# A change to a kernel

A Trainium2 kernel in raw Bass. Each change is traced through the code before it is run; then its result is given, and at the end why.

## The inputs

From the reference program:

~~~python
kernel_name = 'mk_perceiver_d1_seqx_r4_73dd31'
~~~

The reference program's inputs, by name, type and shape:

~~~text
x: float32 [1, 128, 512]
ctx_2048: float32 [1, 12544, 512]
mask_BxS2_ff1: float32 [1, 12544]
L0_xattn_Wq: float32 [512, 512]
L0_xattn_bq: float32 [512]
L0_xattn_Wk: float32 [512, 512]
L0_xattn_bk: float32 [512]
L0_xattn_Wv: float32 [512, 512]
L0_xattn_bv: float32 [512]
L0_xattn_Wqf: float32 [64, 32]
L0_xattn_Wkf: float32 [64, 32]
L0_xattn_Wo: float32 [512, 512]
L0_xattn_bo: float32 [512]
L0_attn_w_qkv: float32 [1536, 512]
L0_attn_w_swiglu: float32 [4096, 512]
L0_attn_w_out: float32 [512, 2048]
L0_ffn_w_router: float32 [2, 512]
L0_ffn_w_fc: float32 [2, 2048, 512]
L0_ffn_w_proj: float32 [2, 512, 2048]
~~~

## The kernel

This version passes the check below. Parts that the changes do not touch are left out, as marked.

~~~python
import concourse.bass as bass
from concourse import mybir
from contextlib import ExitStack
P = 128
D = 512
KC = D // P
NH = 16
HD = D // NH
FD = 64
NF = NH * FD
S_CTX = 12544
HALF = 256
# ... lines 13 to 17 left out
NT = S_CTX // P
GRP = P // HD
GF = GRP * FD
NPAIR = NF // P
PAIR = 2 * HD
JOBS = 4
# ... lines 24 to 26 left out
DEN_EPS = 1e-8
# ... lines 28 to 43 left out
SUM = 3
# ... lines 45 to 51 left out
def perceiver_kernel(nc, x_in, ctx_in, mask_in, wq_in, bq_in, wk_in, bk_in, wv_in, bv_in, bdq_in, bdk_in,
                     bo_in, wo_in, wr_in, stream_in, ident_in, tri_in, out):
    f32, f32r = mybir.dt.float32, mybir.dt.float32r
    ALU, ACT, AX = mybir.AluOpType, mybir.ActivationFunctionType, mybir.AxisListType
    ctx = ExitStack()
    with ctx:
        def sb(name, shape, dt=f32, where=ctx):
            return where.enter_context(nc.sbuf_tensor(name, shape, dt))
        def sem(name):
            return ctx.enter_context(nc.semaphore(name))
# ... lines 62 to 66 left out
        ident = sb("ident", [P, P])
        mask = sb("mask", [P, NT])
        bias_cols = sb("bias_cols", [P, 2 * KC])
        qf_T = sb("qf_T", [P, NPAIR, P])
        ksum_acc = sb("ksum_acc", [P, NF])
        hid_T2 = [ksum_acc[:, i * D:(i + 1) * D].rearrange("p (k t) -> p k t", k=KC) for i in range(2)]
        stat = sb("stat", [P, 32])
# ... lines 74 to 82 stand in the diff
        phase = ExitStack()
        wk_hi = sb("wk_hi", [P, KC, KC, P], f32r, phase)
        wk_lo = sb("wk_lo", [P, KC, KC, P], f32r, phase)
# ... lines 86 to 91 left out
        keys_2 = sb("keys_2", [P, 2, NPAIR, CHUNK], f32r, phase)
        fb = sb("fb", [P, 2, 2, P], f32, phase)
        kf = sb("kf", [P, 2, NPAIR, P], f32, phase)
        kf_2 = sb("kf_2", [P, 2, NPAIR, 2, P], f32r, phase)
        v_2 = sb("v_2", [P, 2, NPAIR, 2, PAIR], f32r, phase)
        phase.close()
        scope = ExitStack()
        kv_parts = sb("kv_parts", [P, NPAIR, 2, P], f32, scope)
# ... lines 100 to 113 stand in the diff
        eq = sb("eq", [P, D])
        w_hi = [sb("w_hi0", [P, KC, D], f32r)]
        gate = sb("gate", [P, 2, D])
        hid = sb("hid", [P, 2, D])
        w_hi.append(sb("w_hi1", [P, KC, D], f32r))
        w_o = sb("w_o", [P, KC, SUM + 1 + D])
# ... lines 120 to 127 left out
        raw_slot(8)
        w_hi += [sb("w_hi3", [P, KC, D], f32r), sb("w_hi4", [P, KC, D], f32r)]
        raw_slot(9)
# ... lines 131 to 140 stand in the diff
                return w_o[:, :, SUM + 1:]
            r = slot_of(g)
            if r < SLOTS_EARLY:
# ... lines 144 to 149 left out
        wexp = kv_parts[:, 0:2, :, :].rearrange("p j x f -> p (j x f)")
        wval = kv_parts[:, 2:4, :, :].rearrange("p j x f -> p (j x f)")
        rcum = kv_parts[:, 4:6, :, :].rearrange("p j x f -> p (j x f)")
# ... lines 153 to 158 left out
        z0 = staged(3 * KC * D, D)
        z0_T = staged(3 * KC * D + D, D).rearrange("p (k t) -> p k t", k=KC)
        q_T = staged(3 * KC * D + 2 * D, D).rearrange("p (k t) -> p k t", k=KC)
# ... lines 162 to 172 stand in the diff
        k_ps, v_ps = [k_bank[:, :], v_bank[:, :]], [kv_bank[1], kv_bank[2]]
        turn_ps = [kv_bank[3], f_ps[1]]
        o_ps = [v_bank, kv_bank[1]]
# ... lines 176 to 182 stand in the diff
        ident_loaded = sem("ident_loaded")
        wk_loaded = [sem(f"wk_loaded{i}") for i in range(3)]
        ctxa_loaded = [sem("ctxa_loaded0"), sem("ctxa_loaded1")]
# ... lines 186 to 193 left out
        tail_small_loaded = sem("tail_small_loaded")
# ... lines 195 to 199 left out
        consts_set = sem("consts_set")
# ... lines 201 to 231 left out
        fsum_ready = sem("fsum_ready")
        kf_ready = sem("kf_ready")
        kf_hi_ready = sem("kf_hi_ready")
        kf_lo_ready = sem("kf_lo_ready")
        ksum_added = sem("ksum_added")
# ... lines 237 to 249 stand in the diff
        actT_ready = sem("actT_ready")
        o_done = sem("o_done")
        squares_ready = sem("squares_ready")
# ... lines 253 to 280 left out
        wk_parts = [slice(0, 1), slice(1, 2), slice(2, 4)]
        ctx0_parts = [(ctx_raw, slice(0, 2), 0), (ctx_raw, slice(2, 4), 0), (ctx_raw_b, slice(0, 2), HALF),
                      (ctx_raw_b, slice(2, 4), HALF)]
# ... lines 284 to 291 left out
        def low_half(eng, g, h):
            eng.wait_ge(w_hi_ready, 2 * SPLIT.index(g) + h + 1)
            ks = slice(2 * h, 2 * h + 2)
            return eng.tensor_tensor(low(g)[:, ks, :], raw(g)[:, ks, :], high(g)[:, ks, :].bitcast(f32),
                                     ALU.subtract)
        block = ctx.enter_context(nc.Block())
        @block.sync
        def _(sp):
# ... lines 300 to 307 left out
            sp.dma_start(ident[:, :], ident_in).then_inc(ident_loaded, 16)
# ... lines 309 to 326 left out
            sp.dma_start(sum_src[0].rearrange("p (k n) -> p k n", k=KC), wo_in).then_inc(sums_loaded, 16)
            sp.dma_start(sum_src[1].rearrange("p (h f) -> p h f", h=2),
                         stream_in[2 * GD[-1]:2 * GD[-1] + 2, :, :].rearrange("h p f -> p h f")).then_inc(sums_loaded, 16)
# ... lines 330 to 336 stand in the diff
            def load_group(g):
                sp.dma_start(raw(g).rearrange("p (h k) n -> p h (k n)", h=2),
                             stream_in[2 * g:2 * g + 2, :, :].rearrange("h p f -> p h f")).then_inc(slot_loaded[slot_of(g)], 16)
            sp.wait_ge(v_done, NT)
            sp.dma_start(w_o[:, :, SUM + 1:], wo_in).then_inc(wo_loaded, 16)
            sp.wait_ge(f_done, JOBS * NT)
            load_group(4)
            load_group(5)
            sp.wait_ge(kv_done, NT + 1)
            sp.wait_ge(ksumT_done, 1)
# ... lines 347 to 349 left out
            for h in range(2):
                sp.dma_start(w_o[:, 2 * h:2 * h + 2, SUM + 1:],
# ... lines 352 to 357 left out
            for b in range(2):
                cols = slice(b * D // 2, (b + 1) * D // 2)
                sp.wait_ge(out_ready, b + 1)
                sp.dma_start(out[0, :, cols], hid[:, 0, cols]).then_inc(out_stored, 16)
            sp.wait_ge(out_stored, 32)
# ... lines 363 to 369 stand in the diff
                pool.wait_ge(var_ready, n)
                pool.tensor_tensor(stat[:, col:col + m], stat[:, col:col + m],
                                   half[:, 0:1].to_broadcast([P, m]), ALU.pow).then_inc(rstd_ready, 1)
            def split_ctx_low(g, s, t, raw=ctx_raw):
                pool.wait_ge(ctx_hi_ready, g - TILES + 1)
                cols = slice(t * P, (t + 1) * P)
                pool.tensor_tensor(ctx_lo[:, s, :, cols], raw[:, :, t % 2 * P:(t % 2 + 1) * P],
# ... lines 377 to 383 stand in the diff
            def period(c, s, splits=TILES):
                n = TILES * c
                for t in range(TILES):
# ... lines 387 to 393 stand in the diff
                               wv_hi[:, KC // 2:KC, :].bitcast(f32), ALU.subtract).then_inc(wv_lo_ready, 1)
            for t in range(TILES):
                split_ctx_low(TILES + t, 1, t, (ctx_raw, ctx_raw_b)[t // 2])
            for t in range(TILES):
                split_ctx_low(2 * TILES + t, 0, t)
                add_features(t, t, first=t == 0)
            with pool.Fori(1, LAST - 3, 2) as c:
                period(c, 1)
                period(c + 1, 0)
            period(LAST - 3, 1)
# ... lines 404 to 420 stand in the diff
            for i in range(2):
                pool.wait_ge(squares_ready, i + 1)
                pool.tensor_tensor(stat[:, 10 + i:11 + i], stat[:, 10 + i:11 + i], rms_eps[:, :], ALU.add)\
# ... lines 424 to 427 left out
            pool.wait_ge(act_ready, 6)
            pool.tensor_scalar(stat[:, 17:18], stat[:, 8:9], 1.0, None, ALU.add).then_inc(z1_scale_ready, 1)
            pool.wait_ge(z1_scale_ready, 1)
            pool.tensor_scalar(x1[:, :], x1[:, :], stat[:, 17:18], stat[:, 16:17], ALU.mult, ALU.subtract)\
# ... lines 432 to 434 left out
        def _(act):
            for i in range(3):
                act.dma_start(wk_raw[:, wk_parts[i], :, :], wk_in[:, wk_parts[i], :, :]).then_inc(wk_loaded[i], 16)
            act.wait_ge(consts_set, 1)
            act.activation(stat[:, 31:32], half[:, :], ACT.Copy)
# ... lines 440 to 442 left out
            def split_tile_high(s, t, raw=ctx_raw):
                act.activation(ctx_hi[:, s, :, t * P:(t + 1) * P], raw[:, :, t % 2 * P:(t % 2 + 1) * P], ACT.Copy)\
                   .then_inc(ctx_hi_ready, 1)
            def keys_high(c, s, m, src, n):
                act.wait_ge(k_done, KC * c + m + 1)
                for h in range(2):
                    rows = slice(PAIR * h, PAIR * (h + 1))
                    act.activation(keys_2[rows, s, 2 * m + h, 0:n], src[rows, 0:n], ACT.Identity,
                                   bias=bias_cols[rows, KC + m:KC + m + 1]).then_inc(k_hi_ready, 1)
            def values_high(n, t, first, bank=v_bank):
                act.wait_ge(v_done, n + 1)
                if not first:
                    act.wait_ge(kv_done, n - 1)
                act.activation(v_2[:, t % 2, :, 0, :], bank[:, :].rearrange("p (j e) -> p j e", e=PAIR),
                               ACT.Copy).then_inc(v_hi_ready, 1)
            def features_share(n, i, first):
                job = JOBS * n + i
                act.wait_ge(f_done, job + 1)
                if not (first and i < 2):
                    act.wait_ge(fsum_ready, job - 1)
                act.activation(fb[:, i % 2, :, :], f_ps[i % 2][:, :].rearrange("p (j x f) -> p j x f", j=2, x=2)
                               [:, :, 1, :], ACT.Copy).then_inc(fb_ready, 1)
            def features_high(n, t):
                act.wait_ge(kf_ready, n + 1)
                act.activation(kf_2[:, t % 2, :, 0, :], kf[:, t % 2, :, :], ACT.Copy).then_inc(kf_hi_ready, 1)
            def features_high_half(t, b):
                act.wait_ge(kf_ready, NT - 1 if t == 0 else NT + b)
                js = slice(b * NPAIR // 2, (b + 1) * NPAIR // 2)
                act.activation(kf_2[:, t, js, 0, :], kf[:, t, js, :], ACT.Copy).then_inc(kf_hi_ready, 1)
            def tile(n, t, first=False, keys=(), splits=()):
                for i in range(2):
                    features_share(n, i, first and t == 0)
                if not (first and t == 0):
                    features_high(n - 1, t - 1)
                values_high(n, t, first)
# ... lines 478 to 483 left out
            def tile_before_last(n, t):
                features_high(n - 1, 1)
                for i in range(JOBS):
                    features_share(n, i, False)
                values_high(n, t, False)
            def tile_last(n, t):
# ... lines 490 to 495 left out
                values_high(n, t, False, k_bank)
                for b in range(2):
                    features_high_half(1, b)
            def qkv_high(i):
                g, k = BEFORE[i // KC], i % KC
                act.activation(high(g)[:, k, :], raw(g)[:, k, :], ACT.Copy).then_inc(qkv_hi_ready, 1)
            def period(c, s, splits=TILES, keys=CHUNK, pieces=0):
                n = TILES * c
                for t in range(TILES):
                    tile(n + t, t, keys=((c + 1, 1 - s, t, k_bank, keys),),
# ... lines 506 to 508 left out
            def split_wk_high(i):
                act.wait_ge(wk_loaded[i], 16)
                act.activation(wk_hi[:, wk_parts[i], :, :], wk_raw[:, wk_parts[i], :, :], ACT.Copy).then_inc(wk_hi_ready, 1)
            def split_ctx0_high(i):
                raw, ks, at = ctx0_parts[i]
                act.activation(ctx_hi[:, 0, ks, at:at + HALF], raw[:, ks, :], ACT.Copy).then_inc(ctx0_hi_ready, 1)
# ... lines 515 to 524 left out
            act.activation(bd[:, 0, :], bdk, ACT.Copy).then_inc(bd_hi_ready, 1)
            act.wait_ge(bias_loaded, 32)
            for m in range(KC):
                keys_high(0, 0, m, k_first[m], CHUNK)
                if m == 0:
                    act.wait_ge(wv_loaded, 16)
                    act.activation(wv_hi[:, :, :], wv_raw, ACT.Copy).then_inc(wv_hi_ready, 1)
# ... lines 532 to 538 left out
            for t in range(TILES):
                tile(t, t, first=t < 2, keys=((1, 1, t, k_bank, CHUNK),), splits=((4 + t // 2, 0, t),))
# ... lines 541 to 556 left out
            def weight_half(g, h):
                ks = slice(2 * h, 2 * h + 2)
                act.activation(high(g)[:, ks, :], raw(g)[:, ks, :], ACT.Copy).then_inc(w_hi_ready, 1)
            tile_before_last(NT - 2, 0)
            act.wait_ge(v_done, TILES * LAST)
# ... lines 562 to 583 stand in the diff
            for b in range(2):
                act.wait_ge(actT_done, b + 1)
                act.activation(act_T[:, 2 * b:2 * b + 2, :], turn_ps[b][:, 0:2 * P].rearrange("p (k t) -> p k t", k=2),
                               ACT.Copy).then_inc(actT_ready, 1)
            weight_high(GG[1])
            def turned_high(n):
                for b in range(2):
                    act.wait_ge(actT_done, 2 * n - 1 + b)
                    act.activation(act_hi[:, 2 * b:2 * b + 2, :], turn_ps[b][:, 0:2 * P].rearrange("p (k t) -> p k t", k=2),
                                   ACT.Copy).then_inc(act_hi_ready, 1)
            turned_high(2)
            act.wait_ge(kv_done, NT + 1)
            weight_high(GU[1])
            act.wait_ge(tail_small_loaded, 16 * 4)
            act.activation(wr_2[:, :, 0:2], w_router[:, :, :], ACT.Copy).then_inc(wr_hi_ready, 1)
            act.wait_ge(group_used, GK + 1)
            act.activation(eq[:, :], k_ps[1], ACT.Square, scale=D ** -0.5, accum_out=stat[:, 10:11])\
               .then_inc(squares_ready, 1)
# ... lines 602 to 608 stand in the diff
            act.wait_ge(group_used, GQ + 1)
            act.wait_ge(squares_ready, 1)
            act.activation(eq[:, :], k_ps[0], ACT.Square, scale=D ** -0.5, accum_out=stat[:, 11:12])\
# ... lines 612 to 619 left out
            def hidden_turned(n):
                act.wait_ge(hidT_done, n + 1)
                t = hid_hi[n % 2][:, :, :] if n in DOWNS else hid_T2[n % 2]
                act.activation(t, f_ps[n % 2][:, :].rearrange("p (k t) -> p k t", k=KC), ACT.Copy)\
# ... lines 624 to 640 left out
            def expert_high(n):
# ... lines 642 to 644 left out
                act.activation(gate[:, n % 2, :], k_ps[n % 2], ACT.Copy, scale=0.5)\
# ... lines 646 to 656 left out
        def _(pe):
# ... lines 658 to 661 left out
            def keys_0(m, b, first=False):
                cols = slice(b * HALF, (b + 1) * HALF)
                for k in range(KC):
                    if first and k % 2 == 0:
# ... lines 666 to 670 left out
            def keys(c, s, m, jobs, n=CHUNK, apart=False):
                pe.wait_ge(ctx_lo_ready, TILES * (c - 1) + n // P)
                pe.wait_ge(k_lo_ready, 2 * (KC * c + m))
                for k in range(KC):
                    last = three(k_bank[:, 0:n], wk_hi[:, m, k, :], wk_lo[:, m, k, :],
# ... lines 676 to 684 left out
            def value_step(n, s, t, k, bank=v_bank):
                last = three(bank[:, :], ctx_hi[:, s, k, t * P:(t + 1) * P], ctx_lo[:, s, k, t * P:(t + 1) * P],
# ... lines 687 to 695 left out
            def values_last(n, s, t, jobs):
# ... lines 697 to 699 left out
                for k in range(KC):
                    value_step(n, s, t, k, k_bank if t else v_bank)
                    feature_job(*jobs[k])
            def values_0(jobs):
# ... lines 704 to 710 left out
                for j in range(NPAIR):
                    last = pe.matmul(kv_bank[j // 4][:, (j % 4) * P:(j % 4 + 1) * P], bdq[:, (j % 2) * P:(j % 2 + 1) * P],
# ... lines 713 to 717 left out
            def feature_job(c, s, n, t, i, first=False):
                if t == 0:
                    pe.wait_ge(k_lo_ready, 2 * (KC * c + i + 1))
                if not (first and t == 0 and i < 2):
                    pe.wait_ge(fsum_ready, JOBS * n + i - 1)
                for j in (2 * i, 2 * i + 1):
                    last = pe.matmul(f_ps[i % 2][:, (j % 2) * 2 * P:(j % 2 + 1) * 2 * P],
# ... lines 725 to 727 left out
            def key_values(n, t, first=False):
                pe.wait_ge(v_lo_ready, n + 1)
                pe.wait_ge(kf_lo_ready, n + 1)
                for j in range(NPAIR):
                    last = key_value(j, t, first and j % 2 == 0, False)
                last.then_inc(kv_done, 1)
            def key_value(j, t, start, stop):
                return pe.matmul(kv_ps[:, j, :, :].rearrange("p x f -> p (x f)"),
# ... lines 736 to 746 stand in the diff
                    jobs = [(0, 0, t, t, i, True) for i in range(JOBS)]
                    if t == 0:
                        values_0(jobs)
# ... lines 750 to 755 left out
                    if t > 0:
                        key_values(t - 1, t + 1, first=t == 1)
            def period(c, s, n_keys=CHUNK):
                n = TILES * c
                for t in range(TILES):
                    jobs = [(c, s, n + t, t, i) for i in range(JOBS)]
# ... lines 762 to 764 left out
            def period_last(c, s):
                n = TILES * c
                for t in range(LAST_TILES):
# ... lines 768 to 792 stand in the diff
                              start=True, stop=True)
            def transposes(ps, src):
                for k in range(KC):
                    last = pe.transpose(ps[:, k * P:(k + 1) * P], src[:, k * P:(k + 1) * P], ident[:, :])
# ... lines 797 to 820 left out
            full = slice(0, D)
# ... lines 822 to 825 left out
            def turn_half(n, b, src):
                pe.wait_ge(act_ready, 2 * n - 1 + b)
                for k in (2 * b, 2 * b + 1):
                    last = pe.transpose(turn_ps[b][:, k % 2 * P:(k % 2 + 1) * P], src[:, k * P:(k + 1) * P], ident[:, :])
# ... lines 830 to 845 left out
            def two_halves(outs, x, w, done, ready, between, n, src):
                with_sum, rest = slice(SUM, SUM + 1 + D // 2), slice(SUM + 1 + D // 2, SUM + 1 + D)
# ... lines 848 to 857 left out
                product(outs[0][:, 0:1 + D // 2], with_sum, 3).then_inc(done[0], 1)
                for k in range(between is not None, KC - 1):
# ... lines 860 to 866 stand in the diff
                    pe.wait_ge(wk_lo_ready, m + 1)
                keys_0(m, 0, m == 0)
            for m in range(KC):
                keys_0(m, 1, m == 0)
                if m == 0:
                    pe.wait_ge(ident_loaded, 16)
                    pe.wait_ge(z0_ready, 2)
                    transposes(f_ps[0], z0).then_inc(z0T_done, 1)
            pe.wait_ge(z0T_ready, 1)
            pe.wait_ge(wq_loaded, 32)
            for m in range(KC):
                for k in range(KC):
                    last = pe.matmul(f_ps[1][:, m * P:(m + 1) * P], wq[:, k, m * P:(m + 1) * P],
# ... lines 880 to 885 left out
                period(c + 1, 0)
            period(LAST - 3, 1)
# ... lines 888 to 928 stand in the diff
            def key_sum(b):
                pe.wait_ge(expk_ready, b + 1)
                pe.matmul(key_sum_ps[b], tri[:, :], wexp[:, halves[b]], start=True, stop=True).then_inc(cum_done, 1)
            pe.wait_ge(tail_small_loaded, 16 * 4)
# ... lines 933 to 940 left out
            def weighted_sum(b):
                pe.wait_ge(wval_ready, b + 1)
                pe.matmul(sum_ps[b], tri[:, :], wval[:, halves[b]], start=True, stop=True).then_inc(cum_done, 1)
            for b, cols in enumerate(halves):
# ... lines 945 to 950 left out
            for _ in range(2):
                pe.matmul(kv_bank[3][:, 0:D // 2], ident[:, :], x_sb[:, 0:D // 2], start=True, stop=True)
            turn_half(3, 0, att)
            weighted_sum(1)
            def hidden_turn(n):
# ... lines 956 to 960 left out
                transposes(f_ps[n % 2], hid[:, n % 2, :]).then_inc(hidT_done, 1)
            def down_outs(last_one):
                return [(half_ps[b][:, 0:D // 2], halves[b]) for b in range(2)] if last_one else [(wide_ps, full)]
            def hidden_down(n, g, first, last_one):
# ... lines 965 to 967 left out
                for ps, cols in down_outs(last_one):
                    for k in range(KC):
                        last = pe.matmul(ps, hid_T2[n % 2][:, k, :], w[:, k, cols], start=(first or last_one) and k == 0,
                                         stop=(last_one or g in WIDE_LAST) and k == KC - 1)
                    if last_one and cols is halves[0]:
                        last.then_inc(half_done, 1)
                last.then_inc(group_used, 1)
            def hidden_down_split(n, g, first, last_one):
# ... lines 976 to 978 left out
                for ps, cols in down_outs(last_one):
                    for x, w, low_w in ((hid_hi, high(g), False), (hid_hi, low(g), True), (hid_lo, high(g), False)):
                        if x is hid_lo:
                            pe.wait_ge(hidT_lo_ready, i + 1)
                        for k in range(KC):
                            if low_w and k % 2 == 0:
                                wait_low(g, k // 2)
                            last = pe.matmul(ps, x[n % 2][:, k, :], w[:, k, cols],
                                             start=(first or last_one) and x is hid_hi and not low_w and k == 0,
                                             stop=(last_one or g in WIDE_LAST) and x is hid_lo and k == KC - 1)
                    if last_one and cols is halves[0]:
# ... lines 990 to 992 left out
            for n in range(nd + 1):
                if n < nd:
# ... lines 995 to 998 left out
                    else:
                        group_turning(GG[0], k_ps[0], 3, att)
# ... lines 1001 to 1033 left out
        def _(dve):
            links = [0]
            def link(ins):
                links[0] += 1
                ins.then_inc(chain, 1)
                dve.wait_ge(chain, links[0])
            def moments_of(src):
                link(dve.bn_stats(stat[:, 0:6], src))
                link(dve.bn_aggr(stat[:, 6:8], stat[:, 0:6]))
                dve.tensor_scalar(stat[:, 8:9], stat[:, 7:8], LN_EPS, None, ALU.add).then_inc(var_ready, 1)
            def normed(n, dst, src, ready):
                dve.wait_ge(rstd_ready, n)
                for cols in halves:
                    dve.tensor_scalar(dst[:, cols], src[:, cols], stat[:, 6:7], stat[:, 8:9],
                                      ALU.subtract, ALU.mult).then_inc(ready, 1)
            def keys_low(c, s, m, src, n):
                for h in range(2):
                    dve.wait_ge(k_hi_ready, 2 * (KC * c + m) + h + 1)
                    rows, other = slice(PAIR * h, PAIR * (h + 1)), slice(PAIR * (1 - h), PAIR * (2 - h))
                    dve.scalar_tensor_tensor(
                        out=keys_2[other, s, 2 * m + h, 0:n], in0=src[rows, 0:n],
                        scalar=bias_cols[rows, KC + m:KC + m + 1],
                        in1=keys_2[rows, s, 2 * m + h, 0:n].bitcast(f32), op0=ALU.add, op1=ALU.subtract)\
                       .then_inc(k_lo_ready, 1)
            def values_low(n, t, bank=v_bank):
                dve.wait_ge(v_hi_ready, n + 1)
                dve.tensor_tensor(v_2[:, t % 2, :, 1, :], bank[:, :].rearrange("p (j e) -> p j e", e=PAIR),
                                  v_2[:, t % 2, :, 0, :].bitcast(f32), ALU.subtract).then_inc(v_lo_ready, 1)
            def features_sum(n, t, i, first):
                if i == 0 and not first:
                    dve.wait_ge(ksum_added, n - 1)
                    dve.wait_ge(kf_lo_ready, n - 1)
                dve.wait_ge(fb_ready, JOBS * n + i + 1)
                dve.tensor_tensor(kf[:, t % 2, 2 * i:2 * i + 2, :],
                                  f_ps[i % 2][:, :].rearrange("p (j x f) -> p j x f", j=2, x=2)[:, :, 0, :],
                                  fb[:, i % 2, :, :], ALU.add).then_inc(fsum_ready, 1)
            def masked_features(n, t):
                dve.wait_ge(fsum_ready, JOBS * n + JOBS)
                dve.tensor_scalar(kf[:, t % 2, :, :], kf[:, t % 2, :, :], 0.0, mask[:, bass.ds(n, 1)], ALU.max,
                                  ALU.mult)\
                   .then_inc(kf_ready, 1)
            def features_low(n, t):
                dve.wait_ge(kf_hi_ready, n + 1)
                dve.tensor_tensor(kf_2[:, t % 2, :, 1, :], kf[:, t % 2, :, :], kf_2[:, t % 2, :, 0, :].bitcast(f32),
                                  ALU.subtract)\
                   .then_inc(kf_lo_ready, 1)
            def features_low_half(t, b):
                js = slice(b * NPAIR // 2, (b + 1) * NPAIR // 2)
                dve.wait_ge(kf_hi_ready, NT - 1 + 2 * t + b)
                dve.tensor_tensor(kf_2[:, t, js, 1, :], kf[:, t, js, :], kf_2[:, t, js, 0, :].bitcast(f32),
                                  ALU.subtract).then_inc(kf_lo_ready, 1)
            def masked_features_last(b):
                js = slice(b * NPAIR // 2, (b + 1) * NPAIR // 2)
                dve.wait_ge(fsum_ready, JOBS * (NT - 1) + 2 * b + 2)
                dve.tensor_scalar(kf[:, 1, js, :], kf[:, 1, js, :], 0.0, mask[:, NT - 1:NT], ALU.max, ALU.mult)\
                   .then_inc(kf_ready, 1)
            def tile(n, t, first=False, keys=()):
                features_sum(n, t, 0, first)
                features_sum(n, t, 1, False)
                if first and t == 0:
# ... lines 1094 to 1097 left out
                for i in range(2, JOBS):
# ... lines 1099 to 1105 left out
            def tile_before_last(n, t):
# ... lines 1107 to 1109 left out
                for i in range(2, JOBS):
# ... lines 1111 to 1113 left out
            def tile_last(n, t):
# ... lines 1115 to 1123 left out
                values_low(n, t, k_bank)
# ... lines 1125 to 1130 left out
            def row_sum(i, k):
                dve.tensor_reduce(row_sums[:, i, k:k + 1], sum_src[i][:, k * D:(k + 1) * D], AX.X, ALU.add)\
                   .then_inc(row_sums_ready, 1)
            def period(c, s, keys=CHUNK, pieces=0, sums=None):
                n = TILES * c
                for t in range(TILES):
# ... lines 1137 to 1141 left out
                    tile(n + t, t, keys=((c + 1, 1 - s, t, k_bank, keys),))
            def queries_out():
                for b in range(2):
                    dve.wait_ge(qf_done, b + 1)
                    dve.tensor_scalar(qf_T[:, 4 * b:4 * b + 4, :], kv_bank[b].rearrange("p (k t) -> p k t", k=4),
# ... lines 1147 to 1172 left out
            dve.tensor_copy(z0_T, f_ps[0][:, :].rearrange("p (k t) -> p k t", k=KC)).then_inc(z0T_ready, 1)
# ... lines 1174 to 1179 left out
            for m in range(KC):
                last = dve.tensor_scalar(q_T[:, m, :], f_ps[1][:, m * P:(m + 1) * P], bias_cols[:, m:m + 1],
                                         None, ALU.add)
# ... lines 1183 to 1185 left out
            for t in range(TILES):
                tile(t, t, first=t < 2, keys=((1, 1, t, k_bank, CHUNK),))
# ... lines 1188 to 1199 left out
            tile_before_last(NT - 2, 0)
            tile_last(NT - 1, 1)
            dve.wait_ge(kv_done, NT)
            dve.tensor_reduce(kv_parts[:, 0:4, 0, :], kv_ps[:, 0:4, :, :].rearrange("p j x f -> p j f x"), AX.X, ALU.add)\
               .then_inc(kv_left[0], 1)
            dve.wait_ge(tail_small_loaded, 16 * 4)
            link(dve.scalar_tensor_tensor(out=x1[:, :], in0=x_sb[:, :], scalar=1.0, in1=bo[:, :], op0=ALU.mult,
                                          op1=ALU.add, accum_out=stat[:, 14:15]))
# ... lines 1208 to 1228 stand in the diff
                                  act_hi[:, 2 * b:2 * b + 2, :].bitcast(f32), ALU.subtract).then_inc(actT_ready, 1)
            def centered(n, ps, waits, col):
                waits[0]()
                link(dve.tensor_scalar(stat[:, col:col + 1], ps[0][:, 0:1], stat[:, 14:15], -1.0 / D, ALU.add, ALU.mult))
                for b, cols in enumerate(halves):
                    if b == 1:
                        waits[1]()
                    dve.scalar_tensor_tensor(out=x1[:, cols], in0=ps[b][:, 1 - b:1 - b + D // 2],
                                             scalar=stat[:, col:col + 1], in1=x1[:, cols], op0=ALU.add, op1=ALU.add)\
                       .then_inc(act_ready, 1)
                    if b == 0:
                        dve.wait_ge(act_ready, 2 * n - 1)
                        dve.bn_stats(moments[:, 0, :], x1[:, cols])
                turned_low(n, 0)
                dve.wait_ge(act_ready, 2 * n)
                links[0] += 1
                dve.bn_stats(moments[:, 1, :], x1[:, halves[1]]).then_inc(chain, 1)
                turned_low(n, 1)
                dve.wait_ge(chain, links[0])
                link(dve.bn_aggr(stat[:, 6:8], moments[:, :, :].rearrange("p b s -> p (b s)")))
            low_pieces(0, 1)
            centered(2, o_ps, [lambda: dve.wait_ge(o_done, 1), lambda: dve.wait_ge(o_done, 2)], 16)
            dve.tensor_scalar(stat[:, 8:9], stat[:, 7:8], LN_EPS, None, ALU.add)
            link(dve.tensor_scalar(stat[:, 9:10], stat[:, 7:8], 1.0 + RMS_EPS, RMS_EPS * LN_EPS, ALU.mult, ALU.add))
            dve.tensor_scalar(rms_eps[:, :], stat[:, 9:10], RMS_EPS, None, ALU.mult).then_inc(var_ready, 1)
# ... lines 1254 to 1259 left out
            def value_product(b, sem_, count):
                cols = halves[b]
                dve.wait_ge(sem_, count)
                dve.scalar_tensor_tensor(out=wval[:, cols], in0=val_ps[b], scalar=stat[:, 9:10], in1=wexp[:, cols],
                                         op0=ALU.mult, op1=ALU.mult).then_inc(wval_ready, 1)
            def gated(b):
                link(dve.tensor_tensor(rcum[:, halves[b]], rcum[:, halves[b]], eq[:, halves[b]], ALU.mult))
            def attended(b):
                dve.wait_ge(cum_done, 3 + b)
                dve.tensor_tensor(att[:, halves[b]], sum_ps[b], rcum[:, halves[b]], ALU.mult).then_inc(act_ready, 1)
            def inverse(b):
                dve.wait_ge(rcum_ready, b + 1)
                link(dve.reciprocal(rcum[:, halves[b]], rcum[:, halves[b]]))
# ... lines 1273 to 1285 left out
            def hidden_low(n):
                dve.wait_ge(hidT_ready, n + 1)
                dve.tensor_tensor(hid_lo[n % 2][:, :, :], f_ps[n % 2][:, :].rearrange("p (k t) -> p k t", k=KC),
# ... lines 1289 to 1291 left out
            for n in range(nd):
# ... lines 1293 to 1295 left out
                link(dve.tensor_tensor(e, k_ps[n % 2], e, ALU.mult))
# ... lines 1297 to 1299 left out
                dve.tensor_tensor(hid[:, n % 2, :], v_ps[n % 2], e, ALU.mult).then_inc(hid_ready, 1)
# ... lines 1301 to 1303 left out
            def wide_added(g, **kw):
                dve.wait_ge(group_used, g + 1)
                link(dve.scalar_tensor_tensor(out=x1[:, :], in0=wide_ps, scalar=1.0, in1=x1[:, :], op0=ALU.mult,
                                              op1=ALU.add, **kw))
# ... lines 1308 to 1310 left out
            dve.tensor_scalar(stat[:, 8:9], stat[:, 7:8], LN_EPS, None, ALU.add).then_inc(var_ready, 1)
# ... lines 1312 to 1314 left out
            dve.tensor_tensor(stat[:, 13:14], stat[:, 8:9], stat[:, 8:9], ALU.mult)
            link(dve.tensor_scalar(logit[:, 0:2], v_ps[0][:, 0:2], stat[:, 8:9], None, ALU.mult))
            link(dve.scalar_tensor_tensor(out=logit[:, 0:2], in0=v_ps[0][:, 2:4], scalar=stat[:, 8:9], in1=logit[:, 0:2],
                                          op0=ALU.mult, op1=ALU.add))
            link(dve.tensor_reduce(logit[:, 2:3], logit[:, 0:2], AX.X, ALU.max))
            dve.tensor_scalar(logit[:, 2:3], logit[:, 2:3], -1.0, None, ALU.mult).then_inc(logit_neg_ready, 1)
            dve.wait_ge(expl_ready, 1)
            link(dve.tensor_reduce(logit[:, 5:6], logit[:, 3:5], AX.X, ALU.add))
            link(dve.reciprocal(logit[:, 5:6], logit[:, 5:6]))
            link(dve.tensor_scalar(logit[:, 3:5], logit[:, 3:5], logit[:, 5:6], stat[:, 13:14], ALU.mult, ALU.mult))
            link(dve.tensor_tensor(logit[:, 6:7], logit[:, 3:4], logit[:, 4:5], ALU.is_ge))
            link(dve.tensor_scalar(logit[:, 7:8], logit[:, 6:7], -1.0, 1.0, ALU.mult, ALU.add))
            link(dve.tensor_tensor(logit[:, 6:8], logit[:, 6:8], logit[:, 3:5], ALU.mult))
            for n in range(2 * nd):
# ... lines 1329 to 1331 left out
                link(dve.tensor_tensor(h, k_ps[n % 2], h, ALU.max))
                dve.scalar_tensor_tensor(out=hid[:, n % 2, :], in0=h, scalar=logit[:, 6 + e:7 + e], in1=h,
                                         op0=ALU.mult, op1=ALU.mult).then_inc(hid_ready, 1)
# ... lines 1335 to 1339 left out
            for b, cols in enumerate(halves):
# ... lines 1341 to 1344 left out
                dve.scalar_tensor_tensor(out=hid[:, 0, cols], in0=half_ps[b][:, 0:D // 2], scalar=stat[:, 18:19],
                                         in1=x1[:, cols], op0=ALU.subtract, op1=ALU.add).then_inc(out_ready, 1)
def kernel(**inputs):
# ... lines 1348 to 1354 left out
    def blocks(w, heads):
        b = np.zeros((HD * heads, FD * heads), w.dtype)
        for h in range(heads):
            b[HD * h:HD * (h + 1), FD * h:FD * (h + 1)] = w.T
# ... lines 1359 to 1397 left out
~~~

## The check

Each version is built for the chip and then run in the instruction-level simulator with its race detector on. The run must end, and the outputs must be finite and agree with the reference within bounds. A version can fail by a data race, a semaphore race, a deadlock, NaN or inf, wrong values, a read of memory that it has not written, or a refusal by the build. The simulator fills memory that was never written with NaN and refuses most reads of bytes that still belong to an earlier tile. The race detector takes semaphore waits and drains, with what follows from them, as order. Queue order serves between TensorE's matmuls and transposes, except in the row-tile case below; on another engine it does not order a compute instruction's write after an earlier compute instruction's read, whatever the distance. It also counts as data races, when nothing orders them, two engines on one PSUM bank and 32-partition quadrant, reads included; two matmuls from different row tiles of one tiling mode into one bank and quadrant; and two Pool instructions in which different Q7 cores both read or both write the same 16 partitions, the cores being counted from each operand's start partition. A wait on an engine's compute instruction covers its earlier compute instructions. Most reads of SBUF or PSUM bytes last written under another tensor's name are refused, padding included.

## Change 1, to the kernel above

~~~diff
--- before.py
+++ after.py
@@ -74,9 +74,7 @@
         moments = sb("moments", [P, 2, 6])
         half = sb("half", [P, 1])
         rms_eps = sb("rms_eps", [P, 1])
-        ones = sb("ones", [P, PAIR])
         row_sums = sb("row_sums", [P, 2, KC])
-        den = sb("den", [P, NH])
         rden = sb("rden", [P, NH])
         logit = sb("logit", [P, 8])
         w_router = sb("w_router", [P, KC, 2])
@@ -100,14 +98,13 @@
         scope.close()
         hid_hi = [sb(f"hid_hi{i}", [P, KC, P], f32r) for i in range(2)]
         hid_lo = [sb(f"hid_lo{i}", [P, KC, P], f32r) for i in range(2)]
-        kv_k = sb("kv_k", [P, NPAIR, PAIR])
-        ksum_k = sb("ksum_k", [P, NPAIR, PAIR])
-        bv = sb("bv", [P, D])
+        read_k = sb("read_k", [P, NPAIR, 2, PAIR])
+        ones_bv = sb("ones_bv", [P, 1 + NPAIR, PAIR])
         bo = sb("bo", [P, D])
         tri = sb("tri", [P, P])
         att = sb("att", [P, D])
         wr_2 = sb("wr_2", [P, KC, 4], f32r)
-        spare = sb("spare", [P, 368 - KC * (SUM + 1)])
+        spare = sb("spare", [P, 368 - PAIR - KC * (SUM + 1)])
         act_hi = sb("act_hi", [P, KC, P], f32r)
         act_lo = sb("act_lo", [P, KC, P], f32r)
         x1 = sb("x1", [P, D])
@@ -131,10 +128,9 @@
         w_hi += [sb(f"w_hi{i}", [P, KC, D], f32r) for i in (5, 6, 7)]
         raw_slot(10)
         halves = [slice(0, D // 2), slice(D // 2, D)]
-        def by_head(a):
-            return a.rearrange("p (h e) -> p h e", e=HD)
         def per_head(a, b):
-            return a[:, b * NH // 2:(b + 1) * NH // 2].unsqueeze(2).to_broadcast([P, NH // 2, HD])
+            return a[:, b * NH // 2:(b + 1) * NH // 2].rearrange("p (j h) -> p j h", h=2).unsqueeze(3)\
+                .to_broadcast([P, NPAIR // 2, 2, HD])
         act_T = hid[:, 1, :].rearrange("p (k t) -> p k t", k=KC)
         def raw(g):
             if g == GD[-1]:
@@ -162,11 +158,8 @@
         bdq = staged(3 * KC * D + 3 * D, GF)
         bdk = staged(3 * KC * D + 3 * D + GF, P)
         sum_src = [early[:, i * KC * D:(i + 1) * KC * D] for i in range(2)]
-        def bank(name):
-            return ctx.enter_context(nc.psum_tensor(name, [P, 512], f32))
-        k_bank = bank("k_bank")
-        v_bank = bank("v_bank")
-        f_ps = [bank("f_ps0"), bank("f_ps1")]
+        side_ps = ctx.enter_context(nc.psum_tensor("side_ps", [P, NPAIR, 2 * P], f32))
+        v_bank, *f_ps, k_bank = [side_ps[:, 2 * b:2 * b + 2, :].rearrange("p a c -> p (a c)") for b in range(4)]
         kv_ps = ctx.enter_context(nc.psum_tensor("kv_ps", [P, NPAIR, 2, P], f32))
         kv_bank = [kv_ps[:, 2 * b:2 * b + 2, :, :].rearrange("p a b c -> p (a b c)") for b in range(4)]
         k_first = [k_bank, v_bank, kv_bank[2], kv_bank[3]]
@@ -176,7 +169,8 @@
         val_ps = [kv_bank[1][:, 0:D // 2], kv_bank[2][:, 0:D // 2]]
         sum_ps = [f_ps[1][:, 0:D // 2], kv_bank[0][:, 0:D // 2]]
         key_sum_ps = [f_ps[0][:, 0:D // 2], v_bank[:, 0:D // 2]]
-        num_ps, den_ps = kv_bank[0:2], [v_bank[:, :], kv_bank[2]]
+        read_ps = kv_bank[0:2]
+        sum_cols, turn_cols = slice(0, 2 * PAIR), slice(PAIR, PAIR + P)
         wide_ps = kv_bank[0]
         half_ps = [kv_bank[3], kv_bank[1]]
         x_loaded = sem("x_loaded")
@@ -237,13 +231,10 @@
         kv_done = sem("kv_done")
         ksumT_done = sem("ksumT_done")
         kv_left = [sem("kv_left0"), sem("kv_left1")]
-        den_left = sem("den_left")
-        bv_den_ready = sem("bv_den_ready")
         kvT_done = sem("kvT_done")
         kv_k_ready = [sem("kv_k_ready0"), sem("kv_k_ready1")]
         kv_zero = sem("kv_zero")
         ksum_ready = sem("ksum_ready")
-        den_done = sem("den_done")
         num_done = sem("num_done")
         act_ready = sem("act_ready")
         actT_done = sem("actT_done")
@@ -330,7 +321,8 @@
             with sp.Fori(4 + NPIECE, NH_CTX) as h:
                 load_half(h)
             sp.wait_ge(k_done, KC * (LAST + 1))
-            sp.dma_start(bv[:, :], bv_in).then_inc(tail_small_loaded, 16)
+            sp.dma_start(ones_bv[:, 1:1 + NPAIR, :], bv_in.rearrange("p (j e) -> p j e", e=PAIR))\
+              .then_inc(tail_small_loaded, 16)
             sp.dma_start(bo[:, :], bo_in).then_inc(tail_small_loaded, 16)
             sp.dma_start(tri[:, :], tri_in).then_inc(tail_small_loaded, 16)
             sp.dma_start(w_router[:, :, :], wr_in).then_inc(tail_small_loaded, 16)
@@ -363,7 +355,6 @@
         @block.gpsimd
         def _(pool):
             pool.memset(half[:, :], -0.5).then_inc(consts_set, 1)
-            pool.memset(ones[:, :], 1.0).then_inc(consts_set, 1)
             pool.memset(ksum_acc[:, :], 0.0).then_inc(consts_set, 1)
             pool.memset(stat[:, 20:21], CUM_EPS).then_inc(consts_set, 1)
             def rstd(n, col, m):
@@ -377,7 +368,7 @@
                                    ctx_hi[:, s, :, cols].bitcast(f32), ALU.subtract).then_inc(ctx_lo_ready, 1)
             def add_features(n, t, first=False):
                 pool.wait_ge(kf_ready, n + 1)
-                pool.wait_ge(consts_set, 3) if first else pool.wait_ge(ksum_added, n)
+                pool.wait_ge(consts_set, 2) if first else pool.wait_ge(ksum_added, n)
                 pool.tensor_tensor(ksum_acc[:, :].rearrange("p (j f) -> p j f", f=P),
                                    ksum_acc[:, :].rearrange("p (j f) -> p j f", f=P), kf[:, t % 2, :, :], ALU.add)\
                     .then_inc(ksum_added, 1)
@@ -387,7 +378,7 @@
                     if t < splits:
                         split_ctx_low(n + 2 * TILES + t, s, t)
                     add_features(n + t, t)
-            pool.wait_ge(consts_set, 3)
+            pool.wait_ge(consts_set, 2)
             rstd(1, 8, 1)
             pool.wait_ge(wv_hi_ready, 1)
             pool.tensor_tensor(wv_lo[:, KC // 2:KC, :], wv_raw[:, KC // 2:KC, :],
@@ -404,17 +395,12 @@
             period(LAST - 2, 0, splits=LAST_TILES)
             period(LAST - 1, 1, splits=0)
             pool.wait_ge(k_done, KC * (LAST + 1))
-            pool.memset(kv_k[:, :, :], 0.0).then_inc(kv_zero, 1)
-            pool.memset(ksum_k[:, :, :], 0.0).then_inc(kv_zero, 1)
+            pool.memset(ones_bv[:, 0, :], 1.0).then_inc(kv_zero, 1)
+            pool.memset(read_k[:, :, :, :], 0.0).then_inc(kv_zero, 1)
             add_features(NT - 2, 0)
             pool.wait_ge(row_sums_ready, 2 * KC)
             pool.wait_ge(v_done, NT)
             pool.tensor_copy(w_o[:, :, SUM], row_sums[:, 0, :]).then_inc(sums_placed, 1)
-            pool.wait_ge(tail_small_loaded, 16 * 4)
-            for b, cols in enumerate(halves):
-                pool.wait_ge(den_left, b + 1)
-                pool.tensor_tensor(by_head(att[:, cols]), by_head(bv[:, cols]), per_head(den, b), ALU.mult)\
-                    .then_inc(bv_den_ready, 1)
             pool.wait_ge(o_done, 2)
             pool.tensor_copy(w_o[:, :, SUM], row_sums[:, 1, :]).then_inc(sums_placed, 1)
             rstd(2, 8, 2)
@@ -562,22 +548,16 @@
             weight_half(GG[0], 0)
             tile_last(NT - 1, 1)
             weight_half(GG[0], 1)
+            act.wait_ge(kv_done, NT + 1)
+            for b in (2, 3):
+                act.activation(kv_parts[:, 2 * b:2 * b + 2, :, :], kv_ps[:, 2 * b:2 * b + 2, :, :], ACT.Copy)\
+                   .then_inc(kv_left[1], 1)
             act.wait_ge(ksumT_done, 1)
             act.wait_ge(kv_zero, 2)
             for h in range(2):
                 rows, cols = slice(FD * h, FD * (h + 1)), slice(HD * h, HD * (h + 1))
-                last = act.activation(ksum_k[rows, :, cols],
-                                      v_bank[rows, :].rearrange("p (j e) -> p j e", e=PAIR)[:, :, cols], ACT.Copy)
+                last = act.activation(read_k[rows, :, 1, cols], side_ps[rows, :, cols], ACT.Copy)
             last.then_inc(ksum_ready, 1)
-            act.wait_ge(kv_done, NT + 1)
-            for b in (2, 3):
-                act.activation(kv_parts[:, 2 * b:2 * b + 2, :, :], kv_ps[:, 2 * b:2 * b + 2, :, :], ACT.Copy)\
-                   .then_inc(kv_left[1], 1)
-            for b in range(2):
-                act.wait_ge(den_done, b + 1)
-                act.activation(den[:, b * NH // 2:(b + 1) * NH // 2],
-                               den_ps[b][:, 0:D // 2].rearrange("p (h e) -> p h e", e=HD)[:, :, 0], ACT.Copy)\
-                   .then_inc(den_left, 1)
             act.wait_ge(v_done, NT)
             act.wait_ge(f_done, JOBS * NT)
             weight_high(GU[0])
@@ -602,7 +582,7 @@
             act.wait_ge(rms_ready, 1)
             for cols in halves:
                 act.activation(wexp[:, cols], k_ps[1][:, cols], ACT.Exp, scale=stat[:, 10:11]).then_inc(expk_ready, 1)
-            act.wait_ge(consts_set, 4)
+            act.wait_ge(consts_set, 3)
             for b, cols in enumerate(halves):
                 act.wait_ge(cum_done, 1 + b)
                 act.activation(rcum[:, cols], key_sum_ps[b], ACT.Identity, bias=stat[:, 20:21]).then_inc(rcum_ready, 1)
@@ -736,11 +716,12 @@
                                  v_2[:, t % 2, j, :, :].rearrange("p x e -> p (x e)"),
                                  kf_2[:, t % 2, j, :, :].rearrange("p x f -> p (x f)"),
                                  start=start, stop=stop, skip_group_check=True)
-            def feature_sums(part, b):
-                for j in range(b * NPAIR // 2, (b + 1) * NPAIR // 2):
-                    last = pe.matmul(v_bank[:, j * PAIR:(j + 1) * PAIR],
-                                     kf[:, 1, j, :] if part else ksum_acc[:, j * P:(j + 1) * P], ones[:, :],
-                                     start=part == 0 and j == 0, stop=part == 1, skip_group_check=True)
+            def feature_sums(part, js):
+                for j in js:
+                    last = pe.matmul(side_ps[:, j, sum_cols].rearrange("p (x e) -> p x e", e=PAIR),
+                                     kf[:, 1, j, :] if part else ksum_acc[:, j * P:(j + 1) * P],
+                                     ones_bv[:, 0:j + 2:j + 1, :], start=part == 0 and j % 2 == 0, stop=False,
+                                     skip_group_check=True)
                 return last
             def period_0():
                 for t in range(TILES):
@@ -768,25 +749,31 @@
                     values_last(n + t, s, t, [(c, s, n + t, t, i) for i in range(JOBS)])
                     if t == 0:
                         key_values(n - 1, 1)
+                def key_values_half(t, b, stop):
+                    pe.wait_ge(kf_lo_ready, NT - 1 + 2 * t + b)
+                    for j in range(b * NPAIR // 2, (b + 1) * NPAIR // 2):
+                        last = key_value(j, t, False, stop)
+                    return last
                 pe.wait_ge(ksum_added, NT - 1)
-                for b in range(2):
-                    feature_sums(0, b)
+                pe.wait_ge(kv_zero, 1)
+                pe.wait_ge(tail_small_loaded, 16 * 4)
                 pe.wait_ge(v_lo_ready, NT - 1)
-                for b in range(2):
-                    pe.wait_ge(kf_lo_ready, NT - 1 + b)
-                    for j in range(b * NPAIR // 2, (b + 1) * NPAIR // 2):
-                        last = key_value(j, 0, False, False)
-                last.then_inc(kv_done, 1)
-                for b in range(2):
-                    pe.wait_ge(kf_ready, NT + b)
-                    last = feature_sums(1, b)
-                last.then_inc(ksumT_done, 1)
+                feature_sums(0, (0, 1))
+                key_values_half(0, 0, False)
+                pe.wait_ge(fsum_ready, JOBS * NT - 1)
+                feature_sums(0, (2, 3))
+                key_values_half(0, 1, False).then_inc(kv_done, 1)
+                pe.wait_ge(fsum_ready, JOBS * NT)
+                feature_sums(0, (4, 5))
+                pe.wait_ge(kf_ready, NT)
+                feature_sums(1, range(4))
+                pe.wait_ge(kf_ready, NT + 1)
+                feature_sums(1, (4, 5))
                 pe.wait_ge(v_lo_ready, NT)
                 for b in range(2):
-                    pe.wait_ge(kf_lo_ready, NT + 1 + b)
-                    for j in range(b * NPAIR // 2, (b + 1) * NPAIR // 2):
-                        last = key_value(j, 1, False, True)
-                    last.then_inc(kv_done, 1)
+                    key_values_half(1, b, True).then_inc(kv_done, 1)
+                feature_sums(0, (6, 7))
+                feature_sums(1, (6, 7)).then_inc(ksumT_done, 1)
             def keep_warm(n, by=None, of=None):
                 for _ in range(n):
                     pe.matmul(k_bank[:, :], ident[:, :] if by is None else by, x_sb[:, :] if of is None else of,
@@ -860,7 +847,7 @@
                     product(outs[1][:, 0:D // 2], rest, k)
                 turn_half(n, 0, src)
                 product(outs[1][:, 0:D // 2], rest, KC - 1).then_inc(done[1], 1)
-            pe.wait_ge(consts_set, 3)
+            pe.wait_ge(consts_set, 2)
             keep_warm(3, ksum_acc[:, 0:P], ksum_acc[:, 0:D])
             for m in range(KC):
                 if m < 3:
@@ -888,41 +875,32 @@
             period(LAST - 2, 0)
             period(LAST - 1, 1, HALF)
             period_last(LAST, 0)
-            def denominators(js):
-                for j in js:
-                    last = pe.matmul(den_ps[j // 4][:, j % 4 * PAIR:(j % 4 + 1) * PAIR], qf_T[:, j, :], ksum_k[:, j, :],
-                                     start=True, stop=True)
-                return last
-            def turned_pairs(b, js, xs):
+            def turned_pairs(js, xs):
                 for j in js:
                     for x in range(xs):
-                        last = pe.matmul(f_ps[b][:, (j % 4) * P:(j % 4 + 1) * P], kv_parts[:, j, x, :], ident[:, :],
-                                         is_transpose=True, start=x == 0, stop=x == xs - 1, skip_group_check=True)
+                        last = pe.matmul(side_ps[:, j, turn_cols], kv_parts[:, j, x, :], ident[:, :],
+                                         is_transpose=True, start=False, stop=x == xs - 1, skip_group_check=True)
                 return last
-            def numerators(b):
+            def read_out(b):
                 pe.wait_ge(kv_k_ready[b], 1)
                 for j in range(4 * b, 4 * b + 4):
-                    last = pe.matmul(num_ps[b][:, j % 4 * PAIR:(j % 4 + 1) * PAIR], qf_T[:, j, :], kv_k[:, j, :],
-                                     start=True, stop=True)
+                    last = pe.matmul(read_ps[b][:, j % 4 * P:(j % 4 + 1) * P], qf_T[:, j, :],
+                                     read_k[:, j, :, :].rearrange("p x e -> p (x e)"), start=True, stop=True)
                 last.then_inc(num_done, 1)
-            pe.wait_ge(ksum_ready, 1)
-            denominators(range(3))
             pe.wait_ge(kv_left[0], 1)
-            turned_pairs(0, range(4), 1).then_inc(kvT_done, 1)
+            turned_pairs(range(4), 1).then_inc(kvT_done, 1)
             for part in range(2):
                 pe.wait_ge(kv_left[1], part + 1)
-                last = turned_pairs(1, (4 + 2 * part, 5 + 2 * part), 2)
+                last = turned_pairs((4 + 2 * part, 5 + 2 * part), 2)
             last.then_inc(kvT_done, 1)
-            denominators(range(3, 4)).then_inc(den_done, 1)
-            denominators(range(4, NPAIR)).then_inc(den_done, 1)
-            numerators(0)
-            numerators(1)
+            pe.wait_ge(ksum_ready, 1)
+            read_out(0)
+            read_out(1)
             def attention_ready(b):
                 pe.wait_ge(actT_ready, b + 1)
             turn_half(1, 0, att)
             pe.wait_ge(wo_loaded, 16)
             pe.wait_ge(sums_placed, 1)
-            pe.wait_ge(den_left, 2)
             two_halves(o_ps, act_T, w_o, [o_done, o_done], attention_ready,
                        lambda: turn_half(1, 1, att), 2, x1)
             group_turning(GK, k_ps[1], 2, x1)
@@ -1208,21 +1186,20 @@
             dve.wait_ge(kv_zero, 2)
             for b in range(2):
                 dve.wait_ge(kvT_done, b + 1)
-                parts = f_ps[b][:, :].rearrange("p (j x e) -> p j e x", j=4, x=2)
+                parts = side_ps[:, 4 * b:4 * b + 4, turn_cols].rearrange("p j (x e) -> p j e x", x=2)
                 for h in range(2):
                     rows, cols = slice(FD * h, FD * (h + 1)), slice(HD * h, HD * (h + 1))
-                    last = dve.tensor_reduce(kv_k[rows, 4 * b:4 * b + 4, cols], parts[rows, :, cols, :], AX.X, ALU.add)
+                    last = dve.tensor_reduce(read_k[rows, 4 * b:4 * b + 4, 0, cols], parts[rows, :, cols, :], AX.X, ALU.add)
                 last.then_inc(kv_k_ready[b], 1)
             for b, cols in enumerate(halves):
                 hs = slice(b * NH // 2, (b + 1) * NH // 2)
-                dve.wait_ge(den_left, b + 1)
-                link(dve.tensor_scalar(rden[:, hs], den[:, hs], DEN_EPS, None, ALU.add))
+                read = read_ps[b].rearrange("p (j x h e) -> p x j h e", x=2, h=2, e=HD)
+                dve.wait_ge(num_done, b + 1)
+                link(dve.tensor_scalar(rden[:, hs].rearrange("p (j h) -> p j h", h=2), read[:, 1, :, :, 0], DEN_EPS, None,
+                                       ALU.add))
                 link(dve.reciprocal(rden[:, hs], rden[:, hs]))
-                dve.wait_ge(bv_den_ready, b + 1)
-                dve.wait_ge(num_done, b + 1)
-                link(dve.tensor_tensor(att[:, cols], num_ps[b][:, 0:D // 2], att[:, cols], ALU.add))
-                dve.tensor_tensor(by_head(att[:, cols]), by_head(att[:, cols]), per_head(rden, b), ALU.mult)\
-                   .then_inc(act_ready, 1)
+                dve.tensor_tensor(att[:, cols].rearrange("p (j h e) -> p j h e", h=2, e=HD), read[:, 0, :, :, :],
+                                  per_head(rden, b), ALU.mult).then_inc(act_ready, 1)
             def turned_low(n, b):
                 dve.wait_ge(act_hi_ready, 2 * (n - 2) + b + 1)
                 dve.tensor_tensor(act_lo[:, 2 * b:2 * b + 2, :], turn_ps[b][:, 0:2 * P].rearrange("p (k t) -> p k t", k=2),
~~~

### Trace

1. Hunks in order.
- `ones`, `den` removed.
- `kv_k`, `ksum_k` become `read_k` [P,8,2,64]; `bv` becomes `ones_bv` [P,9,64]; `spare` loses PAIR.
- `per_head` becomes 4-D.
- Four banks become `side_ps` [P,8,256]: `v_bank` bank 0, `f_ps[0]` bank 1, `f_ps[1]` bank 2, `k_bank` bank 3. Pair j sits in bank j//2.
- `read_ps = kv_bank[0:2]`; `sum_cols` 0:128; `turn_cols` 64:192.
- `den_left`, `bv_den_ready`, `den_done` removed.
- SP loads bv into `ones_bv[:, 1:9]`.
- Pool drops one memset; `consts_set` waits 3 to 2 (twice); `kv_zero` memsets retargeted; the bv·den product goes.
- ACT copies `kv_parts` first, then `side_ps[rows, :, cols]` into `read_k[..., 1, cols]`; `consts_set` 4 to 3.
- PE: `feature_sums` rewritten, `period_last` reordered, `consts_set` 3 to 2, `turned_pairs` accumulates into `side_ps`, `read_out` added, `den_left` wait dropped.
- DVE reduces `side_ps[..., turn_cols]` into `read_k[..., 0, cols]` and reads `read_ps`.

2. Space and `consts_set`. In fp32 columns: `ones_bv` 576 replaces `bv` 512, `spare` gives back 64, `read_k` 1024 equals 512+512. The total does not grow. PSUM stays at 4+4 banks. Increments are now `half`=1, `ksum_acc`=2, `stat[20]`=3, and the waits 2, 2, 3, 2 name the same writers as before.

3. Writers before first read. `ones_bv[:, 0]` is written by the Pool memset (`kv_zero` 1) and rows 1..8 by the DMA. PE waits `kv_zero, 1` and `tail_small_loaded, 64` before `feature_sums(0, (0, 1))`. The slice `0:j + 2:j + 1` picks rows 0 and j+1: rows 0,1 for j=0, rows 0,8 for j=7, in bounds. `read_k` is zeroed (`kv_zero` 2) before the ACT and DVE writes, both of which wait for 2.

4. Are the banks free for `feature_sums`?
- j=0,1, bank 0: the last readers are `values_high` and `values_low` of tile NT-2; `v_lo_ready, NT - 1` covers both.
- j=2,3, bank 1 (`f_ps[0]`): the last job there is i=2 of tile 97, job index 390, whose sum brings `fsum_ready` to 391 = JOBS·NT-1. That is the wait.
- j=4,5, bank 2: job 391, wait 392.
- j=6,7, bank 3: tile NT-1 values sit in `k_bank`; `v_lo_ready, NT` precedes them.
All four close.

5. Written-bits. `start=part == 0 and j % 2 == 0` clears a bank at its even pair; the odd pair overwrites on clear bits in columns 256:384. Part 1 adds. `turned_pairs` with `start=False` adds onto 64:128 (ksum·bv) and overwrites 128:192, whose bits are clear; x=1 then adds on both. Output partitions are features, columns 64:128 hold the high value part plus ksum·bv, and 128:192 the low part. DVE sums x over `turn_cols`, so the numerator is qf·(kv + ksum·bv), the same as num + bv·den. The arithmetic holds.

6. Values of `kv_done`. Before `period_last`'s tail it stands at NT-2+... : `key_values(n - 1, 1)` with n=96 is tile 95, giving 96 = NT-2. `key_values_half(0, 1, False)` gives NT-1, half (1,0) gives NT, half (1,1) gives NT+1. This agrees with `dve.wait_ge(kv_done, NT)` before reading pairs 0:4 and the ACT wait NT+1 for pairs 4:8.

7. The ACT read of `side_ps` against the PE transposes. ACT waits `kv_done, NT + 1`, copies b=2 (`kv_left[1]`=1) and b=3 (`kv_left[1]`=2), waits `ksumT_done, 1` and `kv_zero, 2`, then issues two activations reading `side_ps[rows, :, cols]`. The middle index is all eight pairs, so all four banks: h=0 reads partitions 0:64, columns 0:32; h=1 partitions 64:128, columns 32:64. It then raises `ksum_ready`.
PE after `ksumT_done`: `pe.wait_ge(kv_left[0], 1)`, then `turned_pairs(range(4), 1)` writes `side_ps[:, j, 64:192]` on all 128 partitions of banks 0 and 1. `kv_left[0]` comes from a DVE reduce that waited only `kv_done, NT`; it says nothing of the ACT read. Next `pe.wait_ge(kv_left[1], part + 1)` admits writes to bank 2, then bank 3. Those increments come from the ACT copies issued before the `side_ps` read, and a wait covers only earlier instructions. `pe.wait_ge(ksum_ready, 1)` now stands after all `turned_pairs`; the removed code had it first, and the transposes went to `f_ps` while ACT read `v_bank`.
Is ACT ordered after the transposes instead? Its waits are `ksumT_done` (raised before them) and `kv_zero`; `kvT_done` is not waited on by ACT. The diff context prints both sequences without gaps from `period_last(LAST, 0)` to `read_out`. The columns are disjoint (0:64 against 64:192), but the Trainium skill, "PSUM — Partial Sum Buffer", states that a different address in the same bank and quadrant still collides, and the check counts it. A TensorE write and a ScalarE read of banks 0 to 3 have no order in either direction: a data race.

8. DVE reduce against the same ACT read. DVE waits `kv_zero, 2` and `kvT_done, b + 1`, then reads `side_ps[:, 4b:4b+4, turn_cols]`, rows 0:64 and 64:128. `kvT_done` 1 follows `kv_left[0]` only, and 2 follows `kv_left[1]`. Neither follows `ksum_ready`. VectorE and ScalarE reads of one bank and quadrant are unordered, a second conflict of the same kind. DVE b=0 (banks 0,1) against PE pairs 4..7 (banks 2,3) is disjoint.

9. `read_out` writes `kv_bank[0]` and `[1]`, last read by the DVE reduce behind `kv_left[0]`, which PE has waited for. It waits `ksum_ready` and `kv_k_ready[b]`. DVE b=0 reads bank 0 after `num_done` 1 while PE writes bank 1. Each DVE instruction has at most one PSUM input, and `read[:, 0]` has three free dims. This is ordered.

10. Removed waits. `den_left, 2` guarded `v_bank` for `o_ps[0]`; its ACT read is now covered by `ksum_ready` and its DVE read by `kv_k_ready`. `o_ps[1]` is `kv_bank[1]`, read by DVE for b=1 until `act_ready` 2; `turn_half(1, 1, att)` waits for 2, but its place inside `two_halves` is in lines left out. `turn_half(1, 0)` writes `kv_bank[3]`, released by `kv_left[1]` 2. Pool's dropped `tail_small_loaded` wait guarded only `bv`. DVE's write of `att` has no prior Pool writer now.

11. Deadlock. PE's new waits `fsum_ready` 391 and 392 depend on feature jobs issued in `values_last`, earlier on PE. ACT reaches `ksumT_done` after `kv_done` NT+1, both raised by PE without `kv_left`. No cycle appears in the printed lines.

12. Weighing. Space, counts, accumulation and bank releases close. Step 7 finds no semaphore chain between the ACT read of `side_ps` and `turned_pairs`, a missing order on every schedule, and step 8 repeats it with DVE. No printed operand invites a refusal by the build. The forecast is a PSUM bank conflict reported as a data race, first at `turned_pairs` against the `read_k[rows, :, 1, cols]` copy.

Verdict before the run: it fails with a data race (chance of passing: 6 in 100).

### Result

The version failed with a data race.

~~~text
PsumBankConflict: PSUM bank conflict (core 0): Activation READ(side_ps) and the earlier PE WRITE(side_ps) both use PSUM bank 0, partitions 0-31, and nothing orders them: the earlier instruction is PE instruction #4041 and engine Activation is only synchronized with PE instructions through #4039.
Prior Instruction I-3100 :  PE Matmult out=[dt.float32@side_ps_set+320:[[2048, 128], [1, 128]]] in=[dt.float32@ident_set:[[128, 128], [1, 128]], dt.float32@kv_parts_set+256:[[2048, 128], [1, 128]]] start_tensor_calc=False stop_tensor_calc=True is_transpose=True tile_size=(128, 128) tile_position=(0, 0) 
Current Instruction I-1338 : ACT Activation wait:S[kv_zero]>=2 out=[dt.float32@read_k_set+64:[[1024, 64], [128, 8], [1, 32]]] in=[dt.float32@side_ps_set:[[2048, 64], [256, 8], [1, 32]], 0, 1, 0] func=ActivationFunctionType.Copy 
~~~

## Trying a fix

Step 7 found this fault: the message pairs PE's transpose into `side_ps` at +320, instruction #4041, with the Activation read behind `kv_zero`, synchronized only through #4039. `pe.wait_ge(ksum_ready, 1)` must precede every `turned_pairs`; `kvT_done` then carries that order to DVE, closing step 8's conflict.

~~~diff
--- before.py
+++ after.py
@@ -888,4 +888,5 @@
                                      read_k[:, j, :, :].rearrange("p x e -> p (x e)"), start=True, stop=True)
                 last.then_inc(num_done, 1)
+            pe.wait_ge(ksum_ready, 1)
             pe.wait_ge(kv_left[0], 1)
             turned_pairs(range(4), 1).then_inc(kvT_done, 1)
@@ -894,5 +895,4 @@
                 last = turned_pairs((4 + 2 * part, 5 + 2 * part), 2)
             last.then_inc(kvT_done, 1)
-            pe.wait_ge(ksum_ready, 1)
             read_out(0)
             read_out(1)
~~~

ACT raises `ksum_ready` after both reads of `side_ps`, needing only `kv_done`, `ksumT_done` and `kv_zero`, none of which depends on `turned_pairs`, so the earlier wait closes no cycle. No count or space changes. The remaining risk is a fault hidden so far: accumulation by transposes with `start=False`, or an order that the removed `den_left` waits supplied to left-out lines. The printed chains seem complete, so a pass is likely. Chance of passing: 82 in 100.

The patched version passed the check.

The pass confirms that the patch cures the fault and that both engines' accesses are now ordered; the patched version was not run on a chip. It gives up the overlap of `turned_pairs(range(4), 1)` with ACT's two `kv_parts` copies, which precede `ksum_ready` on ACT, so the `kv_left[1]` waits now add nothing. Moving ACT's reads of `side_ps` ahead of those copies, as the original read `v_bank`, would not be enough alone: `turned_pairs(range(4), 1)` would still wait only for `kv_left[0]`, which DVE raises. With the earlier `ksum_ready` wait kept as well, that order on ACT would allow the overlap again; it was not tested.

## Why change 1 failed

The rule comes from the check and from the Trainium skill, "PSUM — Partial Sum Buffer": two engines must not access one bank and 32-partition quadrant at the same time, even at disjoint columns, and the check counts every such pair that nothing orders. Before the change the transposes wrote `f_ps` and ACT read `v_bank`, which are different banks, and `pe.wait_ge(ksum_ready, 1)` stood ahead of them too. By that page a chip is harmed when the accesses overlap: `PSUM_COLLISION`, status 1004, and mostly wrong read data (not run).

The trace in hindsight. Step 7 decided it and held.

Step 6's n=96 rested on the unprinted `TILES` and `LAST`. Step 10 left `o_ps[1]` open on left-out lines of `two_halves`; the patched version keeps those lines, so the simulator accepts that order. It likewise accepts step 5's accumulation with `start=False`, which settles nothing about the chip. Step 8's second conflict was not reported, since the run stopped earlier; in the patched version the same wait closes it through `kvT_done`.

To carry over. When a change merges separate PSUM tensors so that results share banks, list every engine's access per bank and quadrant and find what orders each pair of accesses from two engines; disjoint columns give no protection. Where a wait is moved later on a queue, check each instruction that it no longer precedes.
